# A change to a kernel

A Trainium2 kernel in raw Bass. Each change is traced through the code before it is run; then its result is given, and at the end why.

## The inputs

The reference program's inputs, by name, type and shape:

~~~text
L0_attn_hidden_states: float32 [4, 512, 256]
L0_attn_Wq: float32 [256, 256]
L0_attn_bq: float32 [256]
L0_attn_Wk: float32 [256, 64]
L0_attn_bk: float32 [64]
L0_attn_Wv: float32 [256, 64]
L0_attn_bv: float32 [64]
L0_attn_Wo: float32 [256, 256]
L0_attn_bo: float32 [256]
L0_ffn_ln_w: float32 [256]
L0_ffn_ff_ln_w: float32 [256]
L0_ffn_wq: float32 [256, 2048]
L0_ffn_wk: float32 [256, 512]
L0_ffn_wv: float32 [256, 512]
L0_ffn_wo: float32 [2048, 256]
L0_ffn_wg: float32 [256, 16]
L0_ffn_w1: float32 [16, 256, 256]
L0_ffn_w3: float32 [16, 256, 256]
L0_ffn_w2: float32 [16, 256, 256]
L1_attn_q_kernel: float32 [256, 2048]
L1_attn_k_kernel: float32 [256, 512]
L1_attn_v_kernel: float32 [256, 512]
L1_attn_out_kernel: float32 [2048, 256]
L1_ffn_in_gamma: float32 [256]
L1_ffn_in_beta: float32 [256]
L1_ffn_agg_w: float32 [256, 256]
L1_ffn_agg_b: float32 [256]
L1_ffn_pn_gamma: float32 [256]
L1_ffn_pn_beta: float32 [256]
L1_ffn_d1_w: float32 [256, 1024]
L1_ffn_d1_b: float32 [1024]
L1_ffn_d2_w: float32 [1024, 256]
L1_ffn_d2_b: float32 [256]
L1_ffn_bc_w: float32 [256, 256]
L1_ffn_bc_b: float32 [256]
L1_ffn_gate_w: float32 [256, 256]
L1_ffn_gate_b: float32 [256]
L1_ffn_out_gamma: float32 [256]
L1_ffn_out_beta: float32 [256]
~~~

## The kernel

This version passes the check below. Parts that the changes do not touch are left out, as marked.

~~~python
import itertools
import numpy as np
import concourse.bass as bass
from concourse import mybir
from contextlib import ExitStack
P = 128
B, S, D = 4, 512, 256
T = S // P
NT = B * T
KC = D // P
E, TOPK, H = 16, 4, 256
HC = H // P
KV = 4
# ... lines 14 to 22 left out
KD = SKV * SD
PARTS = 3
ROWS = PARTS * SD
RT = 32
# ... lines 27 to 30 left out
CAP = B * S
SPARE = E * CAP
# ... lines 33 to 43 left out
        self.sem, self.n = sem, 0
    def up(self, by=1):
        self.n += by
        return (self, self.n)
# ... lines 48 to 60 left out
        for count, value in most.items():
# ... lines 62 to 65 left out
        self.made, self.n = made, 0
# ... lines 67 to 73 left out
        self.before, self.full, self.free = (bank.empty, bank.uses - 1), (bank.filled, bank.uses), (bank.empty, bank.uses)
# ... lines 75 to 80 left out
    def take(self):
        self.n += 1
        return Use(self.banks[(self.n - 1) % len(self.banks)])
class Slot:
    def __init__(self, ap, after):
        self.ap, self.after, self.users = ap, after, []
# ... lines 87 to 89 left out
    def take(self):
        i = self.n % len(self.slots)
        self.slots[i] = Slot(self.slots[i].ap, self.slots[i].users)
        self.n += 1
        return self.slots[i]
# ... lines 95 to 103 left out
def cols(c0, n):
    return slice(c0, c0 + n)
class Plan:
    def __init__(self, nc, io, out, ctx):
# ... lines 108 to 110 left out
        banks = [ctx.enter_context(nc.psum_tensor(f"bank{i}", [P, BANK], F32)) for i in range(8)]
# ... lines 112 to 114 left out
        self.ident = top("ident", [P, P])
# ... lines 116 to 128 left out
        self.q_saved = nc.dram_tensor("q_saved", (2, KV, PARTS, KD, S), F32, kind="Internal").ap()
# ... lines 130 to 146 left out
        s.made = [self.pool_made.up() for _ in range(2)]
# ... lines 148 to 156 left out
        s.b, s.count = b, self.count(f"res_loaded{b}")
# ... lines 158 to 160 left out
        s.after = [(b.empty, b.uses) for b in self.banks]
# ... lines 162 to 169 left out
        s.count, s.after = self.stage_loaded[i], slot.after
        slot.loaded = s.count.up(16 * len(pieces))
        return slot
    def split(self, slot, width, hi, lo, after=None, view=lambda a: a):
        s = self.step("split")
        s.raw, s.hi, s.lo, s.loaded, s.after = view(slot.ap[:, 0:width]), hi, lo, slot.loaded, after
# ... lines 176 to 187 left out
        s.norm, s.tiles, s.eps, s.ready, s.after = norm, tiles, eps, ready, norm.read
# ... lines 189 to 193 left out
    def feature_major(self, srcs, ready, ring, hi, lo, scale=None, scale_ready=None, after=None):
        made, turned = [], []
# ... lines 196 to 206 left out
    def attention(self, ph, wide, roomy, ahead):
# ... lines 208 to 210 left out
        A = Phase()
        A.wide = wide
        A.hd = hd = 128 if wide else 64
        A.nk = nk = KW // hd
# ... lines 215 to 217 left out
        A.scale = 1.0 / float(np.sqrt(hd))
# ... lines 219 to 222 left out
        def fetch_o(c):
            rows = KV * hd
# ... lines 225 to 232 left out
        A.n_all = sb("n_tiles", [P, 4 * D])
# ... lines 234 to 236 left out
        A.w_hi, A.w_lo = (sb(f"w_{s}", [P, 2, KC * WQKV], F32R) for s in ("hi", "lo"))
        A.o_hi, A.o_lo = (sb(f"o_{s}", [P, 2, KV * D], F32R) for s in ("hi", "lo"))
        A.cs, A.sn = sb("cos", [P, T, hd]), sb("sin", [P, T, hd])
        A.lnw = sb("lnw", [P, KC])
        A.mask = sb("mask", [P, 2 * P if wide else S], BF16)
# ... lines 242 to 244 left out
        s.after, s.count = fence, self.count(f"p{ph}_const")
        s.cos, s.sin = (io["rope1_cos"], io["rope1_sin"]) if wide else (io["rope0_cos"], io["rope0_sin"])
        s.norm_w = None if wide else io["L0_ffn_ln_w"]
        A.const = s.count.up(32 if wide else 48)
        s.zeroed, A.masked = self.pool_made.up(), self.pool_made.up()
# ... lines 250 to 262 left out
        A.aT_hi, A.aT_lo = (sb(f"aT_{s}", [P, B, KC, S], F32R) for s in ("hi", "lo"))
# ... lines 264 to 267 left out
        q_st = Ring([sb(f"q{i}", [P, 8, P], F32R)[:, :, :] for i in range(5)])
# ... lines 269 to 271 left out
        oT_hi, oT_lo = (Ring([sb(f"oT_{s}{i}", [P, KV * P], F32R)[:, :] for i in range(2)]) for s in ("hi", "lo"))
        small = Ring([sb(f"small{i}", [P, 3, KV])[:, :, :] for i in range(3)])
        norm = self.norm_buffers(sb, "ln")
        A.r2 = sb("rms", [P, T])
        n_tile = Ring([A.n_all[:, i * D:(i + 1) * D] for i in range(4)])
        if wide:
            sring, tring, wring = (Banks(self.banks[i:j]) for i, j in ((0, 2), (2, 4), (4, 8)))
        else:
            sring, tring = Banks(self.banks[0:4]), Banks(self.banks[4:8])
            wring = tring
# ... lines 282 to 444 left out
        made = Phase()
        for n_piece, _ in enumerate(prepare(0, 0, made)):
# ... lines 447 to 450 left out
        for n_u, (c, b) in enumerate(units):
# ... lines 452 to 462 left out
            steps = [(t, g) for t in range(T) for g in range(nk)]
# ... lines 464 to 537 left out
        for kt in range(prev.nkt):
# ... lines 539 to 549 left out
        s.zeroed, A.blanked = self.pool_made.up(), self.vector_made.up()
        s.after = self.tables_made
        A.blank_count = self.count(f"p{ph}_blanked")
    def clear(self, A, e):
        s = self.step("clear", A)
        s.e, s.after = e, self.sorted_read
# ... lines 556 to 558 left out
        R.rows = Ring(rows)
# ... lines 560 to 578 left out
        s.count, s.after, s.tables = self.count(f"p{ph}_lnw"), w_free, self.tables_made
# ... lines 580 to 586 left out
        R.free = w_free
# ... lines 588 to 592 left out
        for _ in range(wait):
# ... lines 594 to 596 left out
        s.tiles, s.ready, s.after = tiles, [self.res_ready[i] for i in tiles], R.read.norm
# ... lines 598 to 601 left out
        s.use = turn = ring.take()
# ... lines 603 to 606 left out
        s.n, s.use, s.hT, s.tiles, s.squared, s.slots = n, turn, R.hT.take(), tiles, squared, slots
# ... lines 608 to 612 left out
        s.n, s.hT, s.ready, s.use, s.padded, s.after = n, hT, turn.free, ring.take(), padded, R.read.norm
# ... lines 614 to 618 left out
        s.n, s.use, s.after = n, logits, R.read.small
# ... lines 620 to 627 left out
        s.n, s.ready, s.use = n, picked, ring.take()
# ... lines 629 to 631 left out
        s.n, s.use, s.counted, s.slots, s.place = n, ranks, R.counted, slots, R.place.take()
# ... lines 633 to 642 left out
        ready = [s.scaled, s.placed, s.gated]
        yield
        s = self.step("route_send", R)
        s.slots, s.place, s.ready, s.clear = slots, place, ready, R.clear
# ... lines 647 to 661 left out
        A = Phase()
        R = self.routed
        fence = self.fence()
        A.xin = sb("xin", [P, NT, D])
        A.w = sb("w", [P, E, EW])
        A.jump = sb("jump", [P, TOPK * TOPK - 1])
        A.upto = sb("upto", [P, E, E])
        A.day = sb("day", [P, 2])
        A.start = sb("start", [P, 2, E])
        A.iota = sb("iota", [P, 2 + 2 * E + TOPK * TOPK - 1], I32)
# ... lines 672 to 677 left out
        A.gate = sb("gate", [P, LATER])
        A.pick = sb("pick", [P, E])
        A.over = sb("over", [P, E, TOPK * TOPK - 1])
        A.cnt, A.ov, A.end, A.beg, A.lo, A.inn, A.w1 = (sb(n, [P, E]) for n in ("cnt", "ov", "end", "beg", "lo", "inn", "w1"))
        A.cum = sb("cum", [P, E, E])
        A.three, A.sums, A.list = sb("three", [P, 3, E]), sb("sums", [P, 3]), sb("list", [P, 2])
        A.li = sb("li", [1, 2 * P], I32)
        A.which = sb("which", [P, LATER + 1, E], BF16)
        A.one = sb("one", [P, LATER + 1, E])
        upring, turnring, yring = Banks(self.banks[0:2]), Banks(self.banks[2:6]), Banks(self.banks[6:8])
        A.w_count = [self.count(f"p{ph}_w{e}") for e in range(E)]
# ... lines 689 to 696 left out
        for _ in pieces:
            pass
        s = self.step("expert_tables", A)
        s.after = fence
        s.upto = [self.pool_made.up() for _ in range(2)]
        s.iotas = [self.pool_made.up() for _ in range(5)]
        A.tables = [self.vector_made.up() for _ in range(3)]
# ... lines 704 to 747 left out
        A.add_count, A.added = [self.count(f"p{ph}_add{i}") for i in range(2)], [list(R.all_saved), list(self.saved)]
# ... lines 749 to 800 left out
    def small_attention(self, ph, ahead):
# ... lines 802 to 804 left out
        A = Phase()
# ... lines 806 to 808 left out
        A.w_hi, A.w_lo = (sb(f"w_{s}", [P, KC, WW], F32R) for s in ("hi", "lo"))
        A.b_raw, A.sign, A.fill = sb("b_raw", [2, QK]), sb("sign", [2, 1]), sb("fill", [2, S])
        A.b_hi, A.b_st, A.ones = sb("b_hi", [2, QK], F32R), sb("b_st", [2, QK], F32R), sb("ones", [2, S], F32R)
        A.bv, A.bo = sb("bv", [P, KD]), sb("bo", [P, D])
# ... lines 813 to 819 left out
        s.after, s.count = self.boundary, self.count(f"p{ph}_const")
# ... lines 821 to 834 left out
        s.filled, _, s.signed = (self.pool_made.up() for _ in range(3))
# ... lines 836 to 840 left out
        A.q_st = [sb(f"q_st{i}", [P, SKV, S], F32R) for i in range(2)]
        A.k_st = [sb(f"k_st{i}", [P, SKV, S], F32R) for i in range(2)]
# ... lines 843 to 845 left out
        s.after, s.ones, s.count = fence, ones, self.count(f"p{ph}_ones")
        ones_there = s.count.up(16 * 2 * KV)
        uT_hi, uT_lo = (Ring([sb(f"uT_{s}{i}", [P, KC, S], F32R)[:, :, :] for i in range(1)]) for s in ("hi", "lo"))
        qp = Ring([sb(f"qp{i}", [P, 2, S], F32R)[:, :, :] for i in range(2)])
        qp_saved = [self.count(f"p{ph}_save{i}") for i in range(2)]
        A.nmax = sb("nmax", [P, 2, T, KV, 2])
        A.nm_hi = sb("nm_hi", [P, T, KV, 2], F32R)
        A.nm_two = sb("nm_two", [P, 2, T, KV, 2, 2])
        A.nm_p = [sb(f"nm_p{i}", [2 * 8, S], F32R) for i in range(2)]
# ... lines 855 to 857 left out
        rsum = Ring([sb(f"rsum{i}", [P, T, KV])[:, :, :] for i in range(2)])
        o_tm = Ring([sb(f"o_tm{i}", [P, T, D])[:, :, :] for i in range(2)])
        oT_hi, oT_lo = (Ring([sb(f"oT_{s}{i}", [P, KC, S], F32R)[:, :, :] for i in range(1)]) for s in ("hi", "lo"))
# ... lines 861 to 863 left out
        oring, wring, first_ring = Banks(self.banks[6:7]), Banks(self.banks[7:8]), Banks(self.banks[3:6] + self.banks[7:8])
        stacked = [[self.count(f"p{ph}_qk{i}_{part}") for part in range(2)] for i in range(2)]
        nm_stored = [self.count(f"p{ph}_nm{i}") for i in range(2)]
        stack_ready, stack_read, v_aug_of, v_ready, o_tm_of, o_made, nm_done = {}, {}, {}, {}, {}, {}, {}
        nmax_read, nm_p_read, two_read = [None, None], [None, None], [None, None]
# ... lines 869 to 881 left out
        def prelude(b, ring):
# ... lines 883 to 898 left out
                yield
            for x in slots:
                x.users.append(turned)
            yield
            saved = []
            for c0, width, tile in ((D, KD, None), (0, P, 0), (P, P, 1)):
                use = ring.take()
                for k in range(KC + 1):
                    s = self.step("small_product", A)
                    s.c0, s.width, s.uh, s.ul, s.k = c0, width, uh.ap, ul.ap, k
                    s.use, s.ready = use, [u_ready, w_ready, b_ready]
                    if k < KC:
                        yield
                f = self.step("small_parts", A)
                i = qp.n % 2
                f.b, f.width, f.tile, f.use, f.pp, f.sc = b, width, tile, use, qp.take(), 1.0 if tile is None else 1.0 / float(np.sqrt(SD))
                f.hi_made = self.scalar_made.up()
                f.count, f.after = qp_saved[i], stack_ready.get(b - 2)
                saved.append(f.count.up(32 if tile is None else 64))
                f.pp.users.append(saved[-1])
                yield
                yield
            stack_ready[b] = [stacked[b % 2][part].up(16 * 2 * KV) for part in range(2)]
            for part, groups in enumerate((slice(0, 2), slice(2, SKV))):
                for r in range(KV):
                    s = self.step("small_stack", A)
                    s.b, s.k_saved, s.saved, s.free, s.groups, s.count = b, saved[0], saved[1 + r // 2], stack_read.get(b - 2), groups, stacked[b % 2][part]
                    s.r, s.pace = r, pace[0]
                    if part and b:
                        for _ in range(4):
                            yield
            va = v_aug.take()
            use = ring.take()
            v_ready[b], v_aug_of[b] = use.free, va
            for t in range(T):
                s = self.step("small_values", A)
                s.t, s.use, s.uh, s.ul, s.va = t, use, uh.ap, ul.ap, va
                yield
# ... lines 937 to 942 stand in the diff
                        s = self.step("maximum", A)
# ... lines 944 to 971 stand in the diff
            for item in list(later):
                item[0] -= 1
                if item[0] < 0:
                    later.remove(item)
                    item[1]()
        def attend(b, qt):
            if qt == 0:
                o_tm_of[b], o_made[b] = o_tm.take(), None
            otm, va = o_tm_of[b], v_aug_of[b]
            def value(kv, kt, exps, ob, half):
# ... lines 982 to 984 left out
                s.kv, s.kt, s.exps, s.use, s.va, s.v_ready, s.half = kv, kt, exps, ob[0], va.ap, [v_ready[b]], half
# ... lines 986 to 988 left out
                weighed = s.use.full if kt == T - 1 else self.values_weighed.up()
                for pt, _ in exps:
                    pt.users.append(weighed)
                if kt == T - 1:
                    s.o = o_sb.take()
                    if kv % 2 and qt == 3:
                        stack_read[b] = s.use.full
                        va.users.append(s.use.full)
                    later.append([2, lambda: finish(kv, s.o, s.use.free)])
            def finish(kv, o, copied):
                s = self.step("finish", A)
                s.kv, s.o, s.copied, s.use, s.rr, s.otm = kv, o, copied, wring.take(), rsum.take(), otm
                o.users.append(s.use.full)
                s.inverted = self.vector_made.up()
                s.rr.users.append(s.use.free)
                o_made[b] = s.use.free
            for g in range(2):
                kv = qt * 2 + g
                ob = []
                for kt in range(T):
# ... lines 1009 to 1015 stand in the diff
                        if r == KV - 1:
                            for half in range(2):
                                later.append([2 + half, lambda kv=kv, kt=kt, exps=exps, ob=ob, half=half: value(kv, kt, exps, ob, half)])
# ... lines 1019 to 1021 left out
        def tail(b):
# ... lines 1023 to 1025 left out
            for _ in self.feature_major([otm.ap[:, t, :] for t in range(T)], [o_made[b]] * T, wring, oh.ap, ol.ap, after=[oh.after, ol.after]):
# ... lines 1027 to 1032 left out
            for t in range(T):
                s = self.step("small_out", A)
                s.t, s.i, s.use, s.oh, s.ol, s.ready = t, b * T + t, wring.take(), oh.ap, ol.ap, o_ready
                s.res_ready, s.const = self.res_ready[s.i], const
                self.res_ready[s.i] = self.pool_made.up()
                yield
# ... lines 1039 to 1045 stand in the diff
        for _ in prelude(0, first_ring):
            pass
        for b in range(1, B):
            adds[b]()
            measure(b)
        peaks = peaks_of_all()
        for _ in range(LEAD):
            next(peaks, None)
        for b in range(B):
            def beside():
                if b + 1 < B:
                    yield from prelude(b + 1, wring)
                for _ in range(4):
                    yield
                if b:
                    yield from tail(b - 1)
            side = beside()
            if b == B - 1:
                ahead()
            for qt in range(4):
                for n, _ in enumerate(attend(b, qt)):
# ... lines 1067 to 1075 stand in the diff
            tick()
        for _ in tail(B - 1):
            pass
        stack.close()
    def thought(self, ph, final, roomy, ahead):
# ... lines 1081 to 1085 left out
        slot = self.fetch([(slice(0, P), lambda a: a[:, 0:KC * D].rearrange("p (c n) -> p c n", c=KC),
# ... lines 1087 to 1090 left out
        A.gw_hi, A.gw_lo = (sb(f"gw_{s}", [P, KC * D], F32R) for s in ("hi", "lo"))
# ... lines 1092 to 1095 left out
        A.rows = {k: sb("r_" + k, [B, D]) for k in ("in_gamma", "in_beta", "agg_b", "pn_gamma", "pn_beta", "d2_b", "bc_b")}
# ... lines 1097 to 1108 left out
        uT_hi, uT_lo = (Ring([sb(f"uT_{s}{i}", [P, KC, S], F32R)[:, :, :] for i in range(2)]) for s in ("hi", "lo"))
        A.last = sb("last", [B, D])
# ... lines 1111 to 1118 left out
        wring, cring = Banks(self.banks[0:6]), Banks(self.banks[6:8])
# ... lines 1120 to 1143 left out
        def gates(b):
# ... lines 1145 to 1147 left out
            hi, lo = uT_hi.take(), uT_lo.take()
# ... lines 1149 to 1288 left out
def tensor_program(pe, plan):
    w = Gate(pe)
    ident = plan.ident
    experts_at = {e: e * EW for e in range(E)}
    w.wait_ge(plan.constants_made)
    for s in plan.order:
# ... lines 1295 to 1303 left out
        elif s.kind in ("q_product", "q_rotate"):
# ... lines 1305 to 1309 left out
            for k in range(KC):
                hi, lo = A.aT_hi[:, s.b, k, tok], A.aT_lo[:, s.b, k, tok]
# ... lines 1312 to 1325 left out
        elif s.kind == "scores":
# ... lines 1327 to 1331 left out
            for i, (qp, kp) in enumerate(((0, 0), (4, 0), (0, 1))):
                for h in s.heads:
                    rows = slice(0, P) if A.wide else cols(h.j % 2 * A.hd, A.hd)
# ... lines 1335 to 1338 left out
        elif s.kind == "turn":
            o = s.o
            w.wait_ge(s.use.before)
            for j in range(KV):
                w.wait_ge(o.norms[j])
                ins = pe.transpose(s.use.ap[:, j * P:(j + 1) * P], o.probs[j].ap[:, s.kt * P:(s.kt + 1) * P], ident[:, :])
            ins.then_inc(s.use.full[0].sem)
        elif s.kind == "weigh":
            first = s.os[0]
            w.wait_ge(s.use.before)
            for kt in range(first.nkt):
                for o in s.os:
                    w.wait_ge(o.prT_made[kt], o.u.v_made[o.t])
                    ins = pe.matmul(s.use.ap[cols(o.g * A.hd, A.hd), :], o.u.v.ap[:, o.k0 + kt, cols(o.g * A.hd, A.hd)],
                                    o.prT[kt].ap, start=kt == 0, stop=kt == first.nkt - 1)
            ins.then_inc(s.use.full[0].sem)
        elif s.kind == "project_out":
            c = s.o.c
            ohi = A.o_hi[:, c % 2, :].rearrange("p (j n) -> p j n", j=KV)
            olo = A.o_lo[:, c % 2, :].rearrange("p (j n) -> p j n", j=KV)
            out = s.use.ap[:, 0:D]
            w.wait_ge(s.use.before, *s.ready)
            for j in range(KV):
                hi, lo = s.hi.ap[:, cols(j * P, P)], s.lo.ap[:, cols(j * P, P)]
                pe.matmul(out, hi, ohi[:, j, :], start=j == 0, stop=False)
                pe.matmul(out, lo, ohi[:, j, :], start=False, stop=False)
                ins = pe.matmul(out, hi, olo[:, j, :], start=False, stop=j == KV - 1)
            ins.then_inc(s.use.full[0].sem)
        elif s.kind == "small_product":
            part, out = cols(s.c0, s.width), s.use.ap[0:s.width, :]
# ... lines 1369 to 1376 left out
        elif s.kind == "small_values":
            tok, part, out = cols(s.t * P, P), cols(D + KD, KD), s.use.ap[:, s.t * KD:(s.t + 1) * KD]
# ... lines 1379 to 1385 left out
        elif s.kind == "maximum":
            w.wait_ge(s.use.before, *s.ready)
            rows = cols(s.r * RT, ROWS)
            pe.matmul(s.use.ap, A.q_st[s.b % 2][rows, s.g, cols(s.t * P, P)], A.k_st[s.b % 2][rows, s.g, :],
                      start=True, stop=True).then_inc(s.use.full[0].sem)
# ... lines 1391 to 1397 stand in the diff
            w.wait_ge(s.use.before, s.ready)
            pe.matmul(s.use.ap, A.k_st[s.b % 2][rows, s.kv, cols(s.kt * P, P)], A.q_st[s.b % 2][rows, s.kv, :],
                      start=True, stop=True).then_inc(s.use.full[0].sem)
        elif s.kind == "value":
            w.wait_ge(s.use.before, A.zeroed, *s.v_ready)
            part = cols(s.half * S // 2, S // 2)
            for j, (pt, made) in enumerate(s.exps):
                if j == 0 and s.kt:
                    for i in range(2 * KV):
                        pe.matmul(s.use.ap[cols(i % KV * VR, VR), part], A.zero[:, 0:VR], A.zero[:, part], start=False, stop=False)
                w.wait_ge(made)
                ins = pe.matmul(s.use.ap[VR * j:VR * (j + 1), part], s.va[:, s.kt, s.kv, :], pt.ap[:, part],
                                start=s.kt == 0 and s.half == 0, stop=s.kt == T - 1 and s.half == 1)
            if s.half:
                ins.then_inc(s.use.full[0].sem if s.kt == T - 1 else plan.values_weighed.sem)
        elif s.kind == "finish":
            w.wait_ge(s.use.before, s.copied)
            for t in range(T):
                ins = pe.transpose(s.use.ap[:, t * P:(t + 1) * P], s.o.ap[:, t * P:(t + 1) * P], ident[:, :])
            ins.then_inc(s.use.full[0].sem)
        elif s.kind == "small_out":
            tok, part, out = cols(s.t * P, P), cols(D + 2 * KD, D), s.use.ap[:, 0:D]
# ... lines 1420 to 1425 left out
        elif s.kind == "gate":
            ghi = A.gw_hi[:, :].rearrange("p (k n) -> p k n", k=KC)
            glo = A.gw_lo[:, :].rearrange("p (k n) -> p k n", k=KC)
            tok, out = cols(s.t * P, P), s.use.ap[:, 0:D]
            w.wait_ge(s.use.before, *s.ready)
            for k in range(KC):
                pe.matmul(out, s.hi[:, k, tok], ghi[:, k, :], start=k == 0, stop=False)
                pe.matmul(out, s.lo[:, k, tok], ghi[:, k, :], start=False, stop=False)
                ins = pe.matmul(out, s.hi[:, k, tok], glo[:, k, :], start=False, stop=k == KC - 1)
            ins.then_inc(s.use.full[0].sem)
        elif s.kind == "thought_columns":
            w.wait_ge(s.use.before, s.ready)
            for k in range(KC):
                ins = pe.transpose(s.use.ap[:, k * B:(k + 1) * B], s.src[:, k * P:(k + 1) * P], ident[0:B, 0:B])
# ... lines 1440 to 1525 left out
def scalar_program(act, plan):
    w = Gate(act)
    made = plan.scalar_made.sem
    for s in plan.order:
# ... lines 1530 to 1532 left out
        elif s.kind == "split":
            w.wait_ge(s.loaded, s.after)
            act.activation(s.hi, s.raw, ACT.Copy).then_inc(made)
        elif s.kind == "feature":
            w.wait_ge(s.use.full, *s.after)
            act.activation(s.hi, s.use.ap, ACT.Copy, scale=s.scale).then_inc(made)
        elif s.kind == "normed":
            for t, i in enumerate(s.tiles):
                w.wait_ge(s.centred[t], s.rms, s.slots[t].after)
                act.activation(s.slots[t].ap, plan.res[:, i, :], ACT.Copy, scale=A.r2[:, t:t + 1]).then_inc(made)
        elif s.kind == "v_copy":
            w.wait_ge(s.kb.full, s.v.after)
            act.activation(s.v.ap[:, s.t, :], s.kb.ap[:, KW:2 * KW], ACT.Copy).then_inc(made)
        elif s.kind == "q_turn":
            w.wait_ge(s.use.full, s.q.after)
            act.activation(s.q.ap[:, 0:4, :], s.use.ap.rearrange("p (j n) -> p j n", j=QW // P), ACT.Copy).then_inc(made)
        elif s.kind == "k_turn":
            w.wait_ge(s.use.full, s.k.after)
            act.activation(s.k.ap[:, 0, 0:A.nk, cols(s.t * P, P)], s.use.ap[:, 0:A.nk * P].rearrange("p (g n) -> p g n", g=A.nk),
                           ACT.Copy, scale=A.scale).then_inc(made)
# ... lines 1553 to 1557 left out
        elif s.kind == "turn":
            w.wait_ge(s.use.full, s.prT.after)
            act.activation(s.prT.ap, s.use.ap, ACT.Copy).then_inc(s.use.free[0].sem)
        elif s.kind == "weigh":
            w.wait_ge(s.use.full, s.hi.after)
            act.activation(s.hi.ap, s.use.ap, ACT.Copy).then_inc(made)
        elif s.kind == "small_bias":
            w.wait_ge(s.loaded, s.filled)
            act.activation(A.ones[:, :], A.fill[:, :], ACT.Copy).then_inc(made)
            for out, x in s.parts:
                act.activation(out(A.b_hi), x(A.b_raw), ACT.Copy).then_inc(made)
        elif s.kind == "small_parts":
            r = slice(0, s.width)
            w.wait_ge(s.use.full, s.pp.after)
# ... lines 1572 to 1578 stand in the diff
        elif s.kind == "value" and s.o:
            w.wait_ge(s.use.full, s.o.after)
            act.activation(s.o.ap, s.use.ap, ACT.Copy).then_inc(s.use.free[0].sem)
        elif s.kind == "thought_columns":
            w.wait_ge(s.use.full, s.after)
            act.activation(A.tT[:, :, :], s.use.ap[:, 0:KC * B].rearrange("p (k b) -> p k b", k=KC),
                           ACT.Copy).then_inc(s.use.free[0].sem)
# ... lines 1586 to 1592 left out
        elif s.kind == "broadcast":
            w.wait_ge(s.use.full)
            act.activation(A.bcast[:, s.b, :], s.use.ap[:, 0:D], ACT.Copy).then_inc(s.use.free[0].sem)
# ... lines 1596 to 1601 left out
        elif s.kind == "route_turned":
            n = s.n * D
            w.wait_ge(s.use.full, s.hT.after)
            act.activation(s.hT.ap[:, 0:n], s.use.ap[:, 0:n], ACT.Copy).then_inc(s.use.free[0].sem)
# ... lines 1606 to 1609 left out
        elif s.kind == "list_spread":
            for i, use in enumerate(s.uses):
                n = (LATER + 1) // 2
                w.wait_ge(use.full)
                act.activation(A.one[:, i * n:(i + 1) * n, :].rearrange("p d e -> p (d e)"), use.ap,
                               ACT.Copy).then_inc(use.free[0].sem)
        elif s.kind == "block_turn":
            o = s.o
            w.wait_ge(o.turned.full, o.hT.after)
            act.activation(o.hT.ap, o.turned.ap[:, 0:D], ACT.Copy).then_inc(o.turned.free[0].sem)
# ... lines 1620 to 1623 left out
def vector_program(dve, plan):
# ... lines 1625 to 1627 left out
    for s in plan.order:
# ... lines 1629 to 1642 left out
        elif s.kind == "feature":
            w.wait_ge(s.hi_made, *s.after)
            dve.scalar_tensor_tensor(s.lo, s.use.ap, s.scale, s.hi.bitcast(F32), ALU.mult, ALU.subtract).then_inc(s.use.free[0].sem)
        elif s.kind == "normed":
# ... lines 1647 to 1653 left out
            for t, i in enumerate(s.tiles):
                w.wait_ge(None if s.unread else s.saved, s.ready[t])
                dve.tensor_scalar(res[:, i, :], res[:, i, :], n.mv[:, t, 0:1], n.rs[:, t:t + 1],
                                  ALU.subtract, ALU.mult).then_inc(made)
        elif s.kind == "normed_wide":
            n = s.norm
            for t, i in enumerate(s.tiles):
                w.wait_ge(s.rooted, s.ready[t], s.slots[t].after)
                dve.tensor_scalar(s.slots[t].ap, res[:, i, :], n.mv[:, t, 0:1], n.rs[:, t:t + 1],
                                  ALU.subtract, ALU.mult).then_inc(made)
# ... lines 1664 to 1680 left out
        elif s.kind == "q_low":
            x = s.use.ap.rearrange("p (j n) -> p j n", j=QW // P)
            w.wait_ge(s.hi_made, s.q.after)
            dve.tensor_tensor(s.q.ap[:, 4:8, :], x, s.q.ap[:, 0:4, :].bitcast(F32), ALU.subtract).then_inc(s.use.free[0].sem)
        elif s.kind == "k_low":
            tok = cols(s.t * P, P)
            w.wait_ge(s.hi_made, s.k.after)
            dve.scalar_tensor_tensor(s.k.ap[:, 1, 0:A.nk, tok], s.use.ap[:, 0:A.nk * P].rearrange("p (g n) -> p g n", g=A.nk),
                                     A.scale, s.k.ap[:, 0, 0:A.nk, tok].bitcast(F32),
                                     ALU.mult, ALU.subtract).then_inc(s.use.free[0].sem)
# ... lines 1691 to 1698 left out
        elif s.kind == "normalise":
# ... lines 1700 to 1703 left out
            for j in range(KV):
                dve.tensor_scalar(o.probs[j].ap[:, 0:o.w], o.probs[j].ap[:, 0:o.w], o.sm.ap[:, 2, j:j + 1], None,
                                  ALU.mult).then_inc(made)
        elif s.kind == "low_parts":
            w.wait_ge(s.hi_made, s.lo.after)
            dve.tensor_tensor(s.lo.ap, s.use.ap, s.hi.ap.bitcast(F32), ALU.subtract).then_inc(s.use.free[0].sem)
# ... lines 1710 to 1712 left out
        elif s.kind == "small_normed":
            n, t = s.norm, s.t
            w.wait_ge(s.rooted, s.ready, s.slot.after)
            dve.tensor_scalar(s.slot.ap, res[:, s.i, :], n.mv[:, t, 0:1], n.rs[:, t:t + 1],
                              ALU.subtract, ALU.mult).then_inc(made)
# ... lines 1718 to 1721 left out
        elif s.kind == "small_parts":
            r = slice(0, s.width)
            w.wait_ge(s.hi_made)
            dve.scalar_tensor_tensor(s.pp.ap[r, 1, :], s.use.ap[r, :], s.sc, s.pp.ap[r, 0, :].bitcast(F32),
                                     ALU.mult, ALU.subtract).then_inc(s.use.free[0].sem)
# ... lines 1727 to 1731 left out
            ins.then_inc(s.use.free[0].sem)
        elif s.kind == "maximum":
            w.wait_ge(s.use.full, s.after)
# ... lines 1735 to 1746 stand in the diff
            w.wait_ge(s.use.full, s.rr.after, s.otm.after)
            dve.reciprocal(rr, view[:, :, :, SD]).then_inc(made)
            w.wait_ge(s.inverted)
            dve.tensor_tensor(dst, view[:, :, :, 0:SD], rr.unsqueeze(3).to_broadcast([P, T, KV, SD]), ALU.mult).then_inc(s.use.free[0].sem)
# ... lines 1751 to 1753 left out
        elif s.kind == "thought_normed":
            n = s.norm
            for t, i in enumerate(s.tiles):
                w.wait_ge(s.rooted, s.ready[t])
                dve.tensor_scalar(A.u[:, i, :], res[:, i, :], n.mv[:, t, 0:1], n.rs[:, t:t + 1],
                                  ALU.subtract, ALU.mult).then_inc(made)
# ... lines 1760 to 1762 left out
        elif s.kind == "thought_ln":
            n = s.norm
            w.wait_ge(s.loaded, s.aggregated)
            dve.scalar_tensor_tensor(s.dst, s.src, n.mv[:, 0, 0:1], s.gamma[:, :], ALU.subtract, ALU.mult).then_inc(made)
# ... lines 1767 to 1775 left out
        elif s.kind == "thought_bias":
            w.wait_ge(s.ready)
            dve.tensor_tensor(A.th[:, :], A.th[:, :], A.rows["d2_b"][:, :], ALU.add).then_inc(made)
# ... lines 1779 to 1789 left out
        elif s.kind == "thought_out":
            n = s.norm
            w.wait_ge(s.rooted, s.halved)
            for t in range(T):
                u = A.u[:, s.b * T + t, :]
                dve.scalar_tensor_tensor(u, u, n.mv[:, t, 0:1], A.og[:, :], ALU.subtract, ALU.mult).then_inc(made)
# ... lines 1796 to 1824 left out
        elif s.kind == "route_pick":
# ... lines 1826 to 1832 left out
            dve.tensor_tensor(A.ex[:, 0:n, :], A.ext[:, 0:n, 0:E], A.top8[:, 0:n, 0:1].to_broadcast([P, n, E]),
                              ALU.subtract).then_inc(made)
# ... lines 1835 to 1873 left out
        elif s.kind == "list_counts":
# ... lines 1875 to 1879 left out
            dve.tensor_tensor(A.cnt[:, :], plan.next_row[:, :], plan.first_row[:, :], ALU.subtract).then_inc(made)
# ... lines 1881 to 1890 left out
            dve.tensor_tensor(A.beg[:, :], A.end[:, :], A.ov[:, :], ALU.subtract).then_inc(made)
# ... lines 1892 to 1939 left out
def pool_program(pool, plan):
# ... lines 1941 to 1943 left out
    for s in plan.order:
# ... lines 1945 to 1947 left out
        elif s.kind == "constants":
            w.wait_ge(own.turn())
            pool.memset(plan.ident[:, :], 0.0).then_inc(made)
# ... lines 1951 to 1967 left out
        elif s.kind == "split":
            w.wait_ge(s.hi_made)
            w.wait_ge(own.turn())
            pool.tensor_tensor(s.lo, s.raw, s.hi.bitcast(F32), ALU.subtract).then_inc(made)
# ... lines 1972 to 1976 left out
        elif s.kind == "attention_constants":
# ... lines 1978 to 1981 left out
            last = A.mask[:, A.mask.shape[1] - P:]
            pool.affine_select(out=last, in_=last, compare_op=ALU.is_ge, fill=NEG, base=0,
# ... lines 1984 to 2010 left out
        elif s.kind == "small_fills":
# ... lines 2012 to 2014 left out
                w.wait_ge(s.v_zeroed[i])
                w.wait_ge(own.turn())
                pool.memset(v[:, :, :, SD], 1.0).then_inc(made)
# ... lines 2018 to 2028 stand in the diff
            pool.tensor_tensor(plan.res[:, s.i, :], plan.res[:, s.i, :], A.bo[:, :], ALU.add).then_inc(made)
        elif s.kind == "thought_constants":
            w.wait_ge(own.turn())
# ... lines 2032 to 2079 left out
def sync_program(sp, plan):
# ... lines 2081 to 2083 left out
    for s in plan.order:
# ... lines 2085 to 2106 left out
        elif s.kind == "small_constants":
            PRE = "L0_attn_"
            w.wait_ge(*s.after)
            for c0, n, k in ((0, D, "bq"), (D, KD, "bk")):
                sp.dma_start(A.b_raw[:, cols(c0, n)], io[PRE + k].rearrange("(a n) -> a n", a=1).to_broadcast([2, n])).then_inc(s.count.sem, 16)
# ... lines 2112 to 2119 left out
        elif s.kind == "small_parts":
# ... lines 2121 to 2126 left out
            else:
                for i in range(2):
                    to, rows = plan.q_saved[s.b % 2, 2 * s.tile + i], cols(i * KD, KD)
                    sp.dma_start(to[0:PARTS:2].rearrange("m p n -> p m n"),
                                 s.pp.ap[rows, 0, :].bitcast(F32).unsqueeze(1).to_broadcast([KD, 2, S])).then_inc(s.count.sem, 16)
                    sp.dma_start(to[1], s.pp.ap[rows, 1, :].bitcast(F32)).then_inc(s.count.sem, 16)
        elif s.kind == "small_stack":
            qs, ks = A.q_st[s.b % 2], A.k_st[s.b % 2]
            w.wait_ge(s.free, s.k_saved, s.pace)
            rows = cols(s.r * RT, ROWS)
            sp.dma_start(ks[rows, s.groups, :].bitcast(F32),
                         plan.k_saved[s.b % 2].rearrange("m (d g) n -> (m d) g n", g=SKV)[:, s.groups, :]).then_inc(s.count.sem, 16)
            w.wait_ge(s.saved)
            sp.dma_start(qs[rows, s.groups, :].bitcast(F32),
                         plan.q_saved[s.b % 2, s.r].rearrange("m (d g) n -> (m d) g n", g=SKV)[:, s.groups, :]).then_inc(s.count.sem, 16)
        elif s.kind == "thought_constants":
            PRE = "L1_ffn_"
            def row(k):
                return io[PRE + k].rearrange("(a n) -> a n", a=1)
            w.wait_ge(*s.after)
            for k in ("in_gamma", "in_beta", "agg_b"):
                sp.dma_start(A.rows[k][:, :], row(k).to_broadcast([B, D])).then_inc(s.first.sem, 16)
            sp.dma_start(A.agg[:, :, :], chunks(io[PRE + "agg_w"])).then_inc(s.first.sem, 16)
            for k in ("pn_gamma", "pn_beta", "d2_b", "bc_b"):
                sp.dma_start(A.rows[k][:, :], row(k).to_broadcast([B, D])).then_inc(s.count.sem, 16)
# ... lines 2152 to 2155 left out
            for m, k in ((A.gb, "gate_b"), (A.og, "out_gamma"), (A.ob, "out_beta")):
                sp.dma_start(m[:, :], row(k).to_broadcast([P, D])).then_inc(s.count.sem, 16)
            sp.dma_start(A.bc[:, :, :], chunks(io[PRE + "bc_w"])).then_inc(s.count.sem, 16)
        elif s.kind == "thought_last":
            w.wait_ge(s.ready)
            sp.dma_start(A.last[:, :], A.u[P - 1:P, T - 1:NT:T, :]).then_inc(s.count.sem, 16)
# ... lines 2162 to 2171 left out
        elif s.kind == "clear":
            rows = slice(s.e * CAP, (s.e + 1) * CAP) if s.e < E else slice(SPARE, SPARE + P)
# ... lines 2174 to 2244 left out
~~~

## The check

Each version is built for the chip and then run in the instruction-level simulator with its race detector on. The run must end, and the outputs must be finite and agree with the reference within bounds. A version can fail by a data race, a semaphore race, a deadlock, NaN or inf, wrong values, a read of memory that it has not written, or a refusal by the build. The simulator fills memory that was never written with NaN and refuses most reads of bytes that still belong to an earlier tile.

## Change 1, to the kernel above

~~~diff
--- before.py
+++ after.py
@@ -937,6 +937,7 @@
             uh.users.append(use.full)
             ul.users.append(use.full)
         def maxima(b, qt):
+            halves = b == 0 and qt < 2
             for g in (2 * qt, 2 * qt + 1):
                 for t in range(T):
                     for r in (2, 3, 0, 1):
@@ -944,28 +945,35 @@
                         s.b, s.qt, s.g, s.t, s.r, s.use = b, qt, g, t, r, sring.take()
                         s.ready, s.after = [stack_ready[b][min(qt, 1)]], nmax_read[qt % 2]
                         yield
-            return lambda: store_maxima(b, qt, s.use)
-        def store_maxima(b, qt, last):
+                if halves:
+                    store.append(lambda g=g, last=s.use: store_maxima(b, qt, last, cols(g % 2, 1)))
+            if not halves:
+                store.append(lambda: store_maxima(b, qt, s.use, slice(0, 2)))
+        def store_maxima(b, qt, last, groups):
             s = self.step("store_maxima", A)
-            k = qt % 2
-            s.b, s.qt, s.last, s.use = b, qt, last, wring.take()
-            s.after, s.two_after = nm_p_read[k], two_read[k]
+            n = groups.stop - groups.start
+            k, p = qt % 2, groups.start if n == 1 else qt % 2
+            s.b, s.qt, s.last, s.use, s.groups = b, qt, last, wring.take(), groups
+            s.rows, s.nm_p = 2 * KV * n, A.nm_p[p]
+            s.after, s.two_after = nm_p_read[p], two_read[k]
             s.rounded, s.hi, s.lo = (self.vector_made.up() for _ in range(3))
-            nmax_read[k], two_read[k] = s.lo, s.use.full
-            s.count = nm_stored[k]
-            nm_done[b, qt] = nm_p_read[k] = s.count.up(16 * KV)
+            if groups.stop == 2:
+                nmax_read[k], two_read[k] = s.lo, s.use.full
+            s.count = nm_stored[p]
+            nm_p_read[p] = s.count.up(16 * KV)
+            for g in range(groups.start, groups.stop):
+                nm_done[b, 2 * qt + g] = nm_p_read[p]
+        store = []
         def peaks_of_all():
-            store = None
+            since = 0
             for b in range(B):
                 for qt in range(4):
-                    steps = maxima(b, qt)
-                    if store:
-                        for _ in range(4):
-                            next(steps)
-                            yield
-                        store()
-                    store = yield from steps
-            store()
+                    for _ in maxima(b, qt):
+                        yield
+                        since += 1
+                        if store and since % 16 == 4:
+                            store.pop(0)()
+            store.pop(0)()
             yield
         later = []
         def tick():
@@ -1009,7 +1017,7 @@
                     exps = []
                     for r in range(KV):
                         s = self.step("attend", A)
-                        s.b, s.kv, s.kt, s.r, s.ready = b, kv, kt, r, [nm_done[b, qt], ones_there]
+                        s.b, s.kv, s.kt, s.r, s.ready = b, kv, kt, r, [nm_done[b, kv], ones_there]
                         s.use, s.pt = tring.take(), prT.take()
                         exps.append((s.pt, s.use.free))
                         pace[0] = s.use.free
@@ -1039,7 +1047,7 @@
                 yield
             oh.users.append(s.use.full)
             ol.users.append(s.use.full)
-        LEAD = 48
+        LEAD = 32
         values_fill()
         adds[0]()
         measure(0)
@@ -1067,9 +1075,9 @@
                     next(peaks, None)
                     if n % 2:
                         next(side, None)
-                if b == 0:
-                    for _ in range(KV):
-                        next(peaks, None)
+                    if b == 0 and n % 16 == 15:
+                        for _ in range(KV):
+                            next(peaks, None)
             for _ in side:
                 pass
         while later:
@@ -1391,7 +1399,7 @@
         elif s.kind == "store_maxima":
             w.wait_ge(s.use.before, s.lo, s.hi)
             for t in range(T):
-                ins = pe.transpose(s.use.ap[0:16, t * P:(t + 1) * P], A.nm_two[:, s.qt % 2, t].rearrange("p r m g -> p (r m g)"), ident[:, :])
+                ins = pe.transpose(s.use.ap[0:s.rows, t * P:(t + 1) * P], A.nm_two[:, s.qt % 2, t, :, :, s.groups].rearrange("p r m g -> p (r m) g"), ident[:, :])
             ins.then_inc(s.use.full[0].sem)
         elif s.kind == "attend":
             rows = cols(s.r * RT, ROWS + 2)
@@ -1572,7 +1580,7 @@
             act.activation(s.pp.ap[r, 0, :], s.use.ap[r, :], ACT.Copy, scale=s.sc).then_inc(made)
         elif s.kind == "store_maxima":
             w.wait_ge(s.use.full, s.after)
-            act.activation(A.nm_p[s.qt % 2][:, :], s.use.ap[0:16, :], ACT.Copy).then_inc(s.use.free[0].sem)
+            act.activation(s.nm_p[0:s.rows, :], s.use.ap[0:s.rows, :], ACT.Copy).then_inc(s.use.free[0].sem)
         elif s.kind == "attend":
             w.wait_ge(s.use.full, s.pt.after)
             act.activation(s.pt.ap, s.use.ap, ACT.Exp).then_inc(s.use.free[0].sem)
@@ -1735,12 +1743,12 @@
             dve.tensor_reduce(A.nmax[:, s.qt % 2, s.t, s.r, s.g % 2:s.g % 2 + 1], s.use.ap, axis=AX.X, op=ALU.max,
                               negate=True).then_inc(s.use.free[0].sem)
         elif s.kind == "store_maxima":
-            x, two = A.nmax[:, s.qt % 2], A.nm_two[:, s.qt % 2]
+            x, two, hi = A.nmax[:, s.qt % 2, :, :, s.groups], A.nm_two[:, s.qt % 2, :, :, :, s.groups], A.nm_hi[:, :, :, s.groups]
             w.wait_ge(s.last.free, s.two_after)
-            dve.tensor_copy(A.nm_hi[:, :, :, :], x).then_inc(made)
+            dve.tensor_copy(hi, x).then_inc(made)
             w.wait_ge(s.rounded)
-            dve.tensor_copy(two[:, :, :, 0, :], A.nm_hi[:, :, :, :].bitcast(F32)).then_inc(made)
-            dve.tensor_tensor(two[:, :, :, 1, :], x, A.nm_hi[:, :, :, :].bitcast(F32), ALU.subtract).then_inc(made)
+            dve.tensor_copy(two[:, :, :, 0, :], hi.bitcast(F32)).then_inc(made)
+            dve.tensor_tensor(two[:, :, :, 1, :], x, hi.bitcast(F32), ALU.subtract).then_inc(made)
         elif s.kind == "finish":
             rr, dst = s.rr.ap, s.otm.ap[:, :, s.kv * KV * SD:(s.kv + 1) * KV * SD].rearrange("p t (j d) -> p t j d", j=KV)
             view = s.use.ap.rearrange("p (t j r) -> p t j r", t=T, j=KV)
@@ -2018,11 +2026,12 @@
             w.wait_ge(own.turn())
             pool.memset(A.zero[:, :], 0.0).then_inc(made)
         elif s.kind == "store_maxima":
-            qs, np_ = A.q_st[s.b % 2], A.nm_p[s.qt % 2]
+            qs, n = A.q_st[s.b % 2], s.rows // KV
             w.wait_ge(s.use.free)
             for r in range(KV):
                 row = r * RT + ROWS
-                pool.dma_start(qs[row:row + 2, 2 * s.qt:2 * s.qt + 2, :].bitcast(F32), np_[4 * r:4 * r + 4, :].bitcast(F32)).then_inc(s.count.sem, 16)
+                pool.dma_start(qs[row:row + 2, 2 * s.qt + s.groups.start:2 * s.qt + s.groups.stop, :].bitcast(F32),
+                               s.nm_p[n * r:n * r + n, :].bitcast(F32)).then_inc(s.count.sem, 16)
         elif s.kind == "small_out":
             w.wait_ge(s.use.free, s.const)
             w.wait_ge(own.turn())
~~~

### Trace

**Step 1. The hunks, in order.**
- `maxima`: `halves` is true for b=0, qt<2. A store is queued per group there, else per qt.
- `store_maxima`: takes `groups`. It picks `nm_p[p]` and `nm_stored[p]`, uses `nm_two[k]`, and keys `nm_done` by kv. It still calls `wring.take()`.
- `peaks_of_all`: a queued store is issued when `since % 16 == 4`.
- `attend` reads `nm_done[b, kv]`.
- `LEAD` goes from 48 to 32. The four extra `next(peaks)` of b=0 move from each qt's end to each `n % 16 == 15`.
- PE, ACT, DVE and Pool code of `store_maxima` is sliced by group: `s.rows` is 8 or 16, over `nm_two`, `nm_hi`, `nm_p` and `q_st`.

**Step 2. Shapes of a half store.** With n=1, `s.rows = 2*KV*1 = 8`. The transpose input is `p (r m) g`, 4·2·1 = 8 columns, into 8 PSUM rows. ACT copies rows 0:8. Pool has n = 8//4 = 2, so it sends `nm_p[2r:2r+2]` to `qs[row:row+2, one group, :]`, order m. A full store has 16 rows and 4 per r, order (m, g), matching the destination [2, 2, S]. Bytes agree.

**Step 3. Reuse of `nm_p`.** p runs 0, 1, 0, 1 for groups 0 to 3, then 0, 1 for qt=2, 3. ACT waits `s.after = nm_p_read[p]`, the total of the previous four DMAs on that semaphore (64 per store). Pool sends only after `s.use.free`, so two stores never share the semaphore in flight. That line closes both the overwrite and the count.

**Step 4. `nm_two`, `nm_hi`, `nmax`.** Groups 0 and 1 write different columns. `two_read[0]` becomes group 1's `use.full`. The Trainium skill's tensor page says matmuls complete in program order, so group 0's transposes are covered. `nmax_read` takes group 1's `lo`, a later count on the same DVE semaphore. Before a later `nm_hi` write, DVE waits `s.last.free`, raised by a DVE reduction queued after the earlier reads. No fault here.

**Step 5. Is `nm_done[b, kv]` always set when `attend` reads it?** In the new code a store is called at next number 21, 37, 53, 69, then 101, 133, 165 and every 32. Write τ = 32·qt + n for b=0. The count of 16 peaks per group and the constants agree with one yield per r (that yield is in left-out lines 1019 to 1021). Nexts done before group 0: 32 (need 21). Group 1: 32+16+4 = 52 (need 37). kv=2: 72 (53). kv=3: 92 (69). kv=4: 112 (101). kv=6: 152 (133). b=1 starts at 192 (165). Every key exists. The new count is never above the old one at the same τ, so `stack_ready[1]` is not needed earlier either.

**Step 6. Who else holds bank 7?** `wring = Banks(self.banks[7:8])` has one bank. `prelude(b + 1, wring)` does `use = ring.take()`, then three `small_product` steps with a yield after k=0 and k=1, and only then `small_parts`, whose DVE instruction raises `use.free`. Question: what if a store is placed between k=0 and k=2? With the product as use u, the store is use u+1 and its `before` is (empty, u). PE runs `w.wait_ge(s.use.before, s.lo, s.hi)` for the store ahead of the remaining `small_product` steps, since `plan.order` is its queue. `empty` reaches u only after those products. That is a cycle, so the placement must avoid such windows.

**Step 7. Windows.** Side nexts fall at odd n: side next j is at τ = 2j−1, after that body's first `next(peaks)`. Let the first product start at side next a. Tiles repeat every four side nexts (two yields in the loop, two after `small_parts`). A store made before the side next is fatal at τ in [2a, 2a+3], [2a+8, 2a+11] or [2a+16, 2a+19]. The second part of `small_stack` yields 16 times, so `small_values` starts at side next a+28 and holds one use over T steps: fatal at [2a+56, 2a+61]. Some of the yields before a are in left-out lines, so a is unknown, but the passing code constrains it.

**Step 8. Old store times.** Body τ of b=0 makes next number 49 + τ + 4·⌊τ/32⌋. Stores at numbers 69, 101, 133, 165 fall at τ = 20, 48, 76, 104. For b=1 (192 done at its start) they fall at 4, 36, 68, 100. None may hit a window. `stack_ready[1]`, set at τ = 2a+23, must also precede number 129 at τ=72, so 2a ≤ 48.

**Step 9. Values of 2a left.**
- 2, 4: window holds 4. 
- 10, 12, 18, 20: a product window holds 20.
- 26, 28, 34, 36: one holds 36.
- 30, 32, 38, 40, 46, 48: one holds 48.
- 42, 44: the values window (98–103, 100–105) holds 100.
- 8: values window 64–69 holds 68. 16: values window 72–77 holds 76.

Left: 6, 14, 22, 24.

**Step 10. New store times.** Body τ makes number 33 + τ + 4·⌊τ/16⌋, with four more after the side next at τ ≡ 15 mod 16. Number 37 is at τ=4. Number 53 is at τ=16. At τ=31 the body makes number 68, then the side next, then 69 to 72, so the group 3 store lands just after side next 16. Numbers 101, 133, 165 are at τ = 56, 80, 108.

**Step 11. New times against the windows.**
- 2a=6: windows 6–9, 14–17, 22–25. τ=16 is inside 14–17.
- 2a=14: first window 14–17. τ=16 is inside.
- 2a=22: second tile starts at τ=29 and ends at 33. The store after side next 16 (τ=31) is inside; τ=80 is also in 78–83.
- 2a=24: second tile starts at τ=31, k=0 just issued, and the store follows at once. τ=80 is also in 80–85.

Each remaining value puts a new store inside an open use of bank 7. Even the excluded 8 and 16 would be hit, by τ=16 in 16–19.

**Step 12. End of the peaks.** `since` reaches 512, one full store is queued, and the last `store.pop(0)()` finds it. No fault.

**Step 13. Weighing.** Data layout, semaphore totals and dictionary keys hold. The changed cadence moves b=0 stores to τ = 16, 31+, 56 and 80, while `prelude(1, wring)` keeps the single bank over several side steps. By the count in steps 8 to 11, a store's transposes stand on PE before the products or values whose copy must free bank 7. The forecast is a deadlock, certain on every schedule given one yield per r; that hidden yield is the main uncertainty.

Verdict before the run: it deadlocks (chance of passing: 14 in 100).

### Result

The version deadlocked.

~~~text
DeadlockException: Deadlock detected!
simulate(): machine quiescent with 53 timeline(s) still parked — deadlock:
  core 0 I-10976: parked on SemWait { wait: SyncWait { sync_type: semaphore, id: 107, ant_name: Some("bank2_filled"), wait_mode: sem_ge_imm, wait_value: Some(192), wait_reg: None }, receive_overhead_ns: 7 }
  core 0 I-1249: parked on SemWait { wait: SyncWait { sync_type: semaphore, id: 118, ant_name: Some("bank7_empty"), wait_mode: sem_ge_imm, wait_value: Some(232), wait_reg: None }, receive_overhead_ns: 0 }
  core 0 I-22979: parked on SemWait { wait: SyncWait { sync_type: semaphore, id: 117, ant_name: Some("bank7_filled"), wait_mode: sem_ge_imm, wait_value: Some(233), wait_reg: None }, receive_overhead_ns: 8 }
[cut]
~~~

## Trying a fix

Steps 6 and 11 found it. `bank7_empty` 232 is the `before` of use 233, likely a store's transposes on PE; `bank7_filled` 233 is its reader. Use 232's remaining products or values stand behind it. The message is cut. The placement must skip open uses.

~~~diff
--- before.py
+++ after.py
@@ -909,4 +909,5 @@
                     s.use, s.ready = use, [u_ready, w_ready, b_ready]
                     if k < KC:
+                        held[0] = True
                         yield
                 f = self.step("small_parts", A)
@@ -917,4 +918,5 @@
                 saved.append(f.count.up(32 if tile is None else 64))
                 f.pp.users.append(saved[-1])
+                held[0] = False
                 yield
                 yield
@@ -934,4 +936,5 @@
                 s = self.step("small_values", A)
                 s.t, s.use, s.uh, s.ul, s.va = t, use, uh.ap, ul.ap, va
+                held[0] = t < T - 1
                 yield
             uh.users.append(use.full)
@@ -965,4 +968,5 @@
                 nm_done[b, 2 * qt + g] = nm_p_read[p]
         store = []
+        held = [False]
         def peaks_of_all():
             since = 0
@@ -972,5 +976,5 @@
                         yield
                         since += 1
-                        if store and since % 16 == 4:
+                        if store and since % 16 >= 4 and not held[0]:
                             store.pop(0)()
             store.pop(0)()
~~~

`held` covers each yield between the first and last PE step of a prelude use, so no store enters an open use of bank 7. A delay lasts at most about six bodies: group 2 lands by τ=20, group 3 by about 36, and kv=6 by 86, each before its `attend`. Stores of b>=1 keep their old numbers. The remaining risk is a left-out line, such as another yield inside a use, or a second fault behind this one. Chance of passing: 85 in 100.

The patched version passed the check.

The run confirms that keeping stores out of open prelude uses of bank 7 ends the deadlock; it does not show which window was hit, and the patched version was not run on a chip. The patch cures the fault. It gives up the fixed cadence: a queued store may land some steps later. `finish` also calls `wring.take()` without reading `held[0]`, and would meet the same fault if its timing moved into an open use. No run tested the guard around `small_values` alone.

## Why change 1 failed

The deciding rule comes from the code: one bank, uses in order, one PE stream, so no step may take the bank between another use's `take()` and the step that frees it. Before the change only the cadence of the stores protected these lines; there was no guard. On a chip (not run) the wait is equally unsatisfiable, which the Trainium skill's page on debugging hangs lists as a hang cause.

The trace in hindsight. The forecast was right. Step 6 decided it by asking what happens when a store falls between k=0 and k=2; steps 8 to 11 turned that into a forecast, and their counts hold when recounted. The number of prelude yields before the first product and the yield per r in `attend` rest on left-out lines. The failing result fits a bank 7 cycle, and the patched version, which passed, bears it out; neither tells which window was hit first. The trace did not examine `finish`, which also takes `wring`, but its placement was not altered.

To carry over. When a change moves generator steps that take a one-bank ring, list each use held across yields and count whether the moved step lands between its `take()` and the step that frees it. A passing schedule without a guard can also serve to bound hidden yield counts.
